# A change to a kernel

A Trainium2 kernel in raw Bass. Each change is traced through the code before it is run; then its result is given, and at the end why.

## The inputs

From the reference program:

~~~python
kernel_name = 'mk_xattn_ffn_d2_seqx_r4_8ab025'
~~~

The reference program's inputs, by name, type and shape:

~~~text
x: float32 [32, 112, 256]
ctx_1024: float32 [32, 375, 256]
L0_xattn_Wq: float32 [256, 1024]
L0_xattn_Wk: float32 [256, 1024]
L0_xattn_Wv: float32 [256, 1024]
L0_xattn_Wo: float32 [1024, 256]
L0_xattn_bo: float32 [256]
L0_ffn_w1: float32 [1024, 256]
L0_ffn_conv_w: float32 [1024, 1, 3]
L0_ffn_conv_b: float32 [1024]
L0_ffn_w2: float32 [256, 1024]
L1_xattn_Wq: float32 [256, 256]
L1_xattn_Wk: float32 [256, 256]
L1_xattn_Wv: float32 [256, 256]
L1_xattn_Wo: float32 [256, 256]
L1_xattn_q_norm_w: float32 [16]
L1_xattn_k_norm_w: float32 [16]
L1_ffn_w1: float32 [1024, 256]
L1_ffn_b1: float32 [1024]
L1_ffn_w2: float32 [256, 1024]
L1_ffn_b2: float32 [256]
~~~

## The kernel

This version passes the check below. Parts that the changes do not touch are left out, as marked.

~~~python
from contextlib import ExitStack
import numpy as np
import concourse.bass as bass
from concourse import mybir
F32 = mybir.dt.float32
F32R = mybir.dt.float32r
BF16 = mybir.dt.bfloat16
ALU = mybir.AluOpType
ACT = mybir.ActivationFunctionType
AX_X = mybir.AxisListType.X
P = 128
ROUND = 12582912.0
WHOLE = 8388608.0
LN_EPS = 1e-5
RMS_EPS = 1e-6
# ... lines 16 to 19 left out
class Steps:
# ... lines 21 to 28 left out
    def end(self):
        assert self.n == self.per, (self.n, self.per)
    def link(self, eng, ins):
        self.n += 1
        ins.then_inc(self.sem, 1)
        done = self.n if self.round is None else self.round * self.per + (self.base + self.n)
        eng.wait_ge(self.sem, done)
def xattn_ffn_kernel(nc, A, x3_dram, out):
    B, T, D = A["x"].shape
    S = A["ctx"].shape[1]
    INNER = A["wq0"].shape[1]
    F = A["f0w1T"].shape[1]
    H = 16
    DH0 = INNER // H
    DH1 = D // H
    DC = D // P
    IC = INNER // P
    FC = F // P
    KT = 3
    SK = S // KT
    SE = S + S % 2
    HT = 4
    assert SK * KT == S and SK <= P and IC == 8 and FC == 8 and DC == 2 and HT * T <= 512
    CH = 4
    NCH = B // CH
# ... lines 54 to 56 left out
    G = H
    PAIRS = H // 2
    HEADS1 = [8 * c + n for c in range(DC) for n in (0, 4, 2, 6, 1, 5, 3, 7)]
    with ExitStack() as ctx:
        def sb(name, shape, dt=F32):
            return ctx.enter_context(nc.sbuf_tensor(name, shape, dt))
        def sem(name):
            return ctx.enter_context(nc.semaphore(name))
        ps = ctx.enter_context(nc.psum_tensor("ps", [P, 4, 512], F32))
        pt = ctx.enter_context(nc.psum_tensor("pt", [P, 2, 512], F32))
        pa = ctx.enter_context(nc.psum_tensor("pa", [P, 2, 512], F32))
        pt_b0, pt_b1 = (pt[:, n, :].bitcast(BF16) for n in range(2))
        pa_b0 = pa[:, 0, :].bitcast(BF16)
        ident = sb("ident", [P, P])
        identb = sb("identb", [P, P], BF16)
        ones = sb("ones", [P, P])
        mask1 = sb("mask1", [P, 4])
# ... lines 74 to 83 left out
        wk0 = [sb(f"wk0_{n}", [P, DC, INNER], F32R) for n in ("hi", "lo")]
        wv0 = [sb(f"wv0_{n}", [P, DC, INNER], F32R) for n in ("hi", "lo")]
# ... lines 86 to 102 left out
        cT = [sb(f"cT_{n}", [P, DC, SE], F32R) for n in ("hi", "lo")]
# ... lines 104 to 109 left out
        x3_all = room[0:T, 0:B * D].rearrange("p (b d) -> p b d", b=B)
# ... lines 111 to 125 left out
        xn = sb("xn", [T, D])
# ... lines 127 to 131 left out
        am = sb("am", [T, 8])
# ... lines 133 to 141 left out
        qsq = hr[:, 0:D]
        q1b = sb("q1b", [T, D])
        qrs = sb("qrs", [T, 3, H])
        kT1 = sb("kT1", [P, DC, S])
        v1 = sb("v1", [SK, KT, H // 2, 4, DH1])
        q1 = q0_room[:, IC * T:IC * T + DC * 4 * T].rearrange("p (c m t) -> p c m t", c=DC, m=4)
        nmx = sb("nmx", [T, 2 * H])
        rsum = sb("rsum", [T, 2 * H])
# ... lines 150 to 159 left out
        scaled = flat(prob_first)[:, 0:CH * D].rearrange("p (c d) -> p c d", c=CH)
        outc = flat(probT)[0:T, 0:CH * D].rearrange("p (c d) -> p c d", c=CH)
        row_scale = flat(z)[0:T, 0:2 * B].rearrange("p (n b) -> p n b", n=2)
        x3n = hr[:, :].rearrange("p (c d) -> p c d", c=CH)
# ... lines 164 to 171 left out
        row2 = flat(th)[0:T, NCH * FC:NCH * FC + 2 * D].rearrange("p (n d) -> p n d", n=2)
        dg2 = flat(z)[:, 2 * B:2 * B + 2 * D].rearrange("p (n d) -> p n d", n=2)
        names = (
            "const_in wk0_in wv0_in wkv1_in f0w1_in f0w2_in late_in w_hi w_lo ident_ready zeros_ready "
            "wsum_ready wsum_done w_quant f1w1_in f1w2_in "
            "x_in ctx_in cT_ready cT_hi cT_lo k0_ready k0_sb v0_ready v0_sb var0 rstd0 xn0_ready xT0_ready xT0_sb "
            "q0_ready q0_sb xbo_ready scores maxed exped recip normed pT pT_even pT_odd pv o_sb wo_ready x1_ready "
            "var1 rstd1 xq_ready diag_ready xqT_ready rb_ready xqT_sb rb_sb kv1_ready kv1_sb h_ready h_sb conv0 "
            "conv_ready tanh_ready y_ready yT_ready am_ready hr_ready hq_ready hqT_ready hqT_sb ffn_ready x2_ready "
# ... lines 181 to 191 stand in the diff
        def pair_of(i, part):
            if part == OPENING:
# ... lines 194 to 202 stand in the diff
        def _(sp):
            def load_w(dst, src, name):
                sp.dma_start(dst, src).then_inc(s[name], 16)
            def load_ctx(k):
                sp.dma_start(ctok[:], A["ctx"][k].rearrange("(k p) d -> p k d", p=SK)).then_inc(s["ctx_in"], 16)
            def load_x(k):
                sp.dma_start(xin[:], A["x"][k]).then_inc(s["x_in"], 16)
            load_w(ident[:], A["ident"], "ident_ready")
# ... lines 211 to 219 left out
            sp.wait_ge(s["w_lo"], 1)
            load_w(stage[0][:, 0:DC * 2 * D], A["wkv1"].rearrange("(c p) n -> p c n", p=P), "wkv1_in")
            sp.wait_ge(s["w_lo"], 2)
# ... lines 223 to 228 left out
            sp.wait_ge(s["w_lo"], 3)
            load_w(stage[0][:], A["f0w2T"].rearrange("(c p) n -> p c n", p=P), "f0w2_in")
            sp.wait_ge(s["w_quant"], 1)
            load_w(stage[1][:], A["f1w1"].rearrange("(c p) n -> p c n", p=P), "f1w1_in")
            sp.wait_ge(s["w_quant"], 2)
            load_w(stage[0][:], A["f1w2"].rearrange("(c p) n -> p c n", p=P), "f1w2_in")
            def next_inputs(k):
                sp.wait_ge(s["cT_ready"], k * DC)
                load_ctx(k)
                sp.wait_ge(s["xn0_ready"], k)
                sp.wait_ge(s["xbo_ready"], k)
                load_x(k)
            def store_rows(b):
                sp.wait_ge(s["x3_ready"], b + 2)
                sp.dma_start(x3_dram[b], x3[:]).then_inc(s["x3_out"], 16)
# ... lines 244 to 249 left out
            def load_rows(first, end, name):
                sp.dma_start(x3_all[:, first:end, :], x3_rows[:, first:end, :]).then_inc(s[name], 16)
            sp.wait_ge(s["x3_out"], 16 * (B - 1) + 16)
            sp.wait_ge(s["pv"], at(0, CLOSING, B - 1))
            load_rows(0, EARLY, "x3_in")
            sp.wait_ge(s["k1T_ready"], B * DC)
            load_rows(EARLY, B - CH, "x3_in")
            store_rows(B - 1)
            sp.wait_ge(s["x3_out"], 16 * B + 16)
# ... lines 259 to 273 stand in the diff
                if loop:
                    pe.wait_ge(s["x3_ready"], k)
                for c, slot in ((0, 3), (1, 0)):
                    if loop and c == 1:
                        pe.wait_ge(s["kv1_sb"], k * KT - (KT - 1))
                    for t in range(KT):
                        last = pe.transpose(ps[:, slot, t * SK:(t + 1) * SK], ctok[:, t, c * P:(c + 1) * P],
                                            ident[0:SK, 0:SK])
                    last.then_inc(s["cT_ready"], 1)
            def k0_proj(k, pieces, loop):
                if 0 in pieces:
                    pe.wait_ge(s["cT_lo"], k * DC + DC)
                    if loop:
                        pe.wait_ge(s["kv1_sb"], k * KT)
# ... lines 288 to 304 stand in the diff
                for c in range(DC):
                    last = pe.transpose(ps[:, 0, c * T:(c + 1) * T], xn0[:, c * P:(c + 1) * P], ident[0:T, 0:T])
                last.then_inc(s["xT0_ready"], 1)
# ... lines 308 to 315 left out
            def scores(i, part, b):
                layer, p = pair_of(i, part)
                if part != OPENING or i >= 2:
                    pe.wait_ge(s["exped"], at(i - 1, part, b))
# ... lines 320 to 329 left out
            def turn(i, part, b):
                for n in range(2):
                    pe.wait_ge(s["normed"], 2 * at(i, part, b) + n + 1)
                    if part != OPENING or i >= 1:
                        pe.wait_ge(s["pT_odd" if n else "pT_even"], at(i, part, b))
# ... lines 335 to 338 left out
            def values0(i, part, b):
                p = pair_of(i, part)[1]
                pe.wait_ge(s["pT_even"], at(i + 1, part, b))
                pe.wait_ge(s["pT_odd"], at(i + 1, part, b))
# ... lines 343 to 349 left out
                last.then_inc(s["pv"], 1)
            def values1(i, part, b):
                p = pair_of(i, part)[1]
                pe.wait_ge(s["pT_even"], at(i + 2, part, b))
                pe.wait_ge(s["pT_odd"], at(i + 2, part, b))
# ... lines 355 to 362 left out
                last.then_inc(s["pv"], 2)
# ... lines 364 to 366 left out
            def wo1_product(b):
                pe.wait_ge(s["o_sb"], b * 3 + 3)
                for c in range(DC):
                    last = pe.matmul(ps[0:T, 3, 0:D], oT1[:, c, :], wo1[:, c, :], start=(c == 0), stop=(c == DC - 1))
                last.then_inc(s["wo1_ready"], 1)
            def wo0_product(b, half):
                pe.wait_ge(s["o_sb"], b * 3 + (half + 1))
                for j in range(HT * half, HT * half + HT):
# ... lines 375 to 380 stand in the diff
                    if part != OPENING and pair_of(i + AHEAD, part) == (1, HT):
                        pe.wait_ge(s["q1_sb_act"], b + 1)
# ... lines 383 to 395 stand in the diff
                    if i >= 3 and i % 2 == 1 and pair_of(i - 3, part)[0] == 0:
                        values0(i - 3, part, b)
                        values0(i - 2, part, b)
                    if i >= 3 and pair_of(i - 3, part) in ((1, 0), (1, 2), (1, 4), (1, 6)):
                        values1(i - 3, part, b)
                    if part != CLOSING and i >= count - 2:
                        k = 0 if part == OPENING else b + 1
                        if i == count - 2:
                            pe.wait_ge(s["exped"], at(count - 1, part, b))
                        kv1_proj(k, i - (count - 2))
                if part != CLOSING:
                    pe.wait_ge(s["exped"], at(count, part, b))
                    kv1_proj(k, 2)
                if part == MIDDLE:
                    wo1_product(b)
                turn(count - 1, part, b)
                if part == CLOSING:
                    values1(PAIRS - 2, part, b)
                    wo1_product(b)
                else:
                    values0(count - 2, part, b)
                    wo0_product(k, 0)
            def rest(b, last_batch):
                values0(G - 1, MIDDLE, b - 1)
                if not last_batch:
# ... lines 421 to 433 stand in the diff
                        last = pe.matmul(pt[:, j // HT, (j % HT) * T:(j % HT + 1) * T], f0w1[:, c, j * P:(j + 1) * P],
                                         xqT[:, c, :], start=(c == 0), stop=(c == DC - 1))
                    if j % HT == HT - 1:
                        last.then_inc(s["h_ready"], 1)
# ... lines 438 to 443 stand in the diff
                    last = pe.transpose(pa[0:T, j // HT, (j % HT) * P:(j % HT + 1) * P], th[:, j, :], ident[:])
                    if j % HT == HT - 1:
# ... lines 446 to 452 stand in the diff
                        pe.wait_ge(s["hq_ready"], b * 2 + (j // HT + 1))
                    last = pe.transpose((pt_b0, pt_b1)[j // HT][:, (j % HT) * T:(j % HT + 1) * T],
# ... lines 455 to 475 left out
                if not last_batch:
                    pe.wait_ge(s["q0_sb"], b * 2 + 3)
                    scores(0, MIDDLE, b)
                pe.wait_ge(s["k1T_sb"], b * DC + DC)
                pe.wait_ge(s["xn2T_sb"], b + 1)
                for c in range(DC):
                    last = pe.matmul(pa[0:T, 0, 0:D], xn2T[:, c, :], wq1[:, c, :], start=(c == 0), stop=(c == DC - 1))
# ... lines 483 to 498 stand in the diff
                        scores(i, CLOSING, b)
            def weight_sum(n):
                pe.wait_ge(s["wsum_ready"], n + 1)
                pe.matmul(pt[:, 0, n:n + 1], ones[:], wmean[:, n:n + 1], start=True, stop=True)\
# ... lines 503 to 522 left out
            pe.wait_ge(s["k0_sb"], IC)
# ... lines 524 to 545 left out
            pe.transpose(pt[0:1, 0, 0:T], t8[0:T, 0, 0:1], ident[0:T, 0:T]).then_inc(s["g_ready"], 1)
            pe.wait_ge(s["g_used"], 2)
            pe.matmul(pt[:, 1, 0:1], ones[0:1, :], t8[0:1, 1, 0:1], start=True, stop=True).then_inc(s["g_ready"], 1)
# ... lines 549 to 555 left out
            def transpose_rows(c):
# ... lines 557 to 562 left out
                last.then_inc(s["xq3T_ready"], 1)
            transpose_rows(0)
            for c in range(NCH):
                pe.wait_ge(s["xq3T_sb"], c + 2)
                for i in range(4):
                    u = c * 4 + i
                    if u >= 3:
                        pe.wait_ge(s["hA_max"], u)
# ... lines 571 to 574 left out
            pe.transpose(pt[0:1, 0, 0:P], t8[:, 2, 0:1], ident[:]).then_inc(s["g_ready"], 1)
            pe.wait_ge(s["g_used"], 4)
            pe.matmul(pt[:, 1, 0:1], ones[0:1, :], t8[0:1, 3, 0:1], start=True, stop=True).then_inc(s["g_ready"], 1)
            def hidden_again(c, i):
                u = c * 4 + i
                if u >= 2:
                    pe.wait_ge(s["hB_relu"], 2 * u - 2)
                hidden(c, i, hidden_b[u % 2]).then_inc(s["hB_ready"], 1)
            def second(c, n):
                if n == 0:
                    pe.wait_ge(s["hB_q"], c * 4 + 6)
                if n % 2 == 0:
                    pe.wait_ge(s["o3_scaled"], c * 2 + (n // 2 + 1))
                dst = (pt if n < 2 else pa)[0:T, n % 2, 0:D]
# ... lines 589 to 591 left out
                if n % 2 == 1:
                    last.then_inc(s["o3_ready"], 1)
# ... lines 594 to 596 left out
            pe.wait_ge(s["row_sb"], 1)
            for n in range(2):
                last = pe.matmul(pa[0:T, n, 0:D], ones[:, 0:T], dg2[:, n, :], start=True, stop=True)
            last.then_inc(s["row_ready"], 1)
            pe.wait_ge(s["row_sb"], 2)
# ... lines 602 to 609 left out
        def _(act):
            def copy(dst, src):
                return act.activation(dst, src, ACT.Copy)
            def ctx_hi(k):
                for c, slot in ((0, 3), (1, 0)):
                    act.wait_ge(s["cT_ready"], k * DC + (c + 1))
                    copy(cT[0][:, c, 0:S], ps[:, slot, 0:S]).then_inc(s["cT_hi"], 1)
            def k0_copy(k, pieces):
                for j in pieces:
                    act.wait_ge(s["k0_ready"], k * IC + (j + 1))
                    copy(kT0[:, j, 0:S], ps[:, (j + 1) % 4, 0:S]).then_inc(s["k0_sb"], 1)
            def x0_copy(k):
                act.wait_ge(s["xT0_ready"], k + 1)
                copy(xn0T[:], ps[:, 0, 0:DC * T].rearrange("p (c t) -> p c t", c=DC)).then_inc(s["xT0_sb"], 1)
            def v0_copy(k, pieces):
                for i in pieces:
                    act.wait_ge(s["v0_ready"], k * 6 + (i + 1))
                    copy(v0[0:SK, i // 2, (i % 2) * 512:(i % 2 + 1) * 512], v0_bank(i))\
                        .then_inc(s["v0_sb"], 1)
            def turned(i, part, b):
                act.wait_ge(s["pT"], 2 * at(i, part, b) + 1)
                copy(probT[:, 2 * (i % 4), :, :], pt[0:SK, 0, 0:KT * T].rearrange("p (k t) -> p k t", k=KT))\
                    .then_inc(s["pT_even"], 1)
            def exps(i, part, b):
                layer, p = pair_of(i, part)
                act.wait_ge(s["maxed"], at(i + 1, part, b))
                if layer == 1 and p % 2 == 0:
                    act.wait_ge(s["q1_rstd"], b * 4 + (p // 2 + 1))
                if part != OPENING or i >= 4:
                    act.wait_ge(s["pT"], 2 * at(i - 3, part, b))
                for n in range(2):
                    g = layer * H + 2 * p + n
                    h = HEADS1[2 * p + n]
                    scale = 1.0 if layer == 0 else qrs[:, 2, h:h + 1]
                    ins = act.activation(prob(i, n), ps[0:T, 2 * (i % 2) + n, 0:S], ACT.Exp, bias=nmx[:, g:g + 1],
                                         scale=scale, accum_out=rsum[:, g:g + 1])
                ins.then_inc(s["exped"], 1)
            def kv1_copy(b, t):
                act.wait_ge(s["kv1_ready"], b * KT + (t + 1))
                copy(k1[:, t, :], ps[0:SK, t, 0:D])
                act.activation(k1a[:, t, :], ps[0:SK, t, 0:D], ACT.Square)
                copy(v1[:, t, :, 0:4:3, :], ps[0:SK, t, D:2 * D].rearrange("p (j o e) -> p j o e", o=2, e=DH1))\
                    .then_inc(s["kv1_sb"], 1)
            def attention(part, b):
# ... lines 654 to 660 stand in the diff
                        copy(oT[:, 0:HT, :], pa[:, 0, 0:HT * T].rearrange("p (j t) -> p j t", j=HT))\
                            .then_inc(s["o_sb"], 1)
                    if i >= 1:
# ... lines 664 to 669 stand in the diff
                if part != CLOSING:
                    kv1_copy(k, 2)
                    act.wait_ge(s["pv"], at(count, part, b))
# ... lines 673 to 680 stand in the diff
                    ctx_hi(b + 1)
                    k0_copy(b + 1, range(0, 4))
                act.wait_ge(s["xqT_ready"], b + 1)
                copy(xqT[:], pt_b0[:, 0:DC * T].rearrange("p (c t) -> p c t", c=DC)).then_inc(s["xqT_sb"], 1)
                act.wait_ge(s["rb_ready"], b + 1)
                copy(rb[:], pa[:, 1, 0:T]).then_inc(s["rb_sb"], 1)
                if not last_batch:
                    k0_copy(b + 1, [4])
                for j in range(FC):
                    if j % HT == 0:
                        act.wait_ge(s["h_sb"], b * 2 + (j // HT + 1))
                    act.activation(z[:, j, :], hp[:, j, 0:T], ACT.Identity, bias=convb[:, j:j + 1],
                                   scale=convw[:, j, 0:1]).then_inc(s["conv0"], 1)
# ... lines 694 to 705 left out
                act.activation(hr[:, F // 2:F], pa[0:T, 1, :], ACT.Copy, scale=am[:, 4:5]).then_inc(s["hr_ready"], 1)
# ... lines 707 to 712 left out
                for c in range(DC):
                    act.wait_ge(s["k1T_ready"], b * DC + (c + 1))
                    copy(kT1[:, c, :], pa[:, c, 0:S]).then_inc(s["k1T_sb"], 1)
                if not last_batch:
                    v0_copy(b + 1, [3])
                act.wait_ge(s["xn2T_ready"], b + 1)
                copy(xn2T[:], pt[:, 0, 0:DC * T].rearrange("p (c t) -> p c t", c=DC)).then_inc(s["xn2T_sb"], 1)
                if not last_batch:
                    exps(0, MIDDLE, b)
                act.wait_ge(s["q1_ready"], b + 1)
                act.wait_ge(s["q1_rope"], b + 1)
# ... lines 724 to 737 stand in the diff
                act.wait_ge(s[arrived], 16)
                copy(flat(dst[0], F32R), src).then_inc(s["w_hi"], 1)
                if n == 0:
# ... lines 741 to 767 left out
            def centre(c):
                for n in range(CH):
                    row = x3_all[:, bass.ds(c * CH + n, 1), :].rearrange("p a d -> p (a d)")
                    act.activation(x3n[:, n, :], row, ACT.Relu,
                                   bias=row_scale[:, 1, bass.ds(c * CH + n, 1)],
                                   scale=row_scale[:, 0, bass.ds(c * CH + n, 1)]).then_inc(s["xn3_ready"], 1)
            def xqT3_copy(c):
                act.wait_ge(s["xq3T_ready"], c + 1)
# ... lines 776 to 786 left out
            act.wait_ge(s["xq3_ready"], NCH - 1)
# ... lines 788 to 790 left out
            def relu(c, i):
                u = c * 4 + i
                act.wait_ge(s["hB_ready"], u + 1)
                if u >= 4:
                    act.wait_ge(s["hB_q"], u - 1)
                for f in range(2):
                    n = 2 * i + f
                    act.activation(hrel[u % 4][:, f, :], hidden_b[u % 2][:, f, :], ACT.Relu,
                                   bias=t8[:, 5, n:n + 1], scale=t8[:, 4, n:n + 1]).then_inc(s["hB_relu"], 1)
            for i in range(4):
                relu(0, i)
            act.wait_ge(s["row_ready"], 1)
            copy(row2[:], pa[0:T, 0:2, 0:D]).then_inc(s["row_sb"], 1)
# ... lines 804 to 807 left out
        def _(dve):
            step = Steps(s["dve_steps"], DVE_STEPS)
            def link(ins):
                step.link(dve, ins)
# ... lines 812 to 830 left out
            def turned(i, part, b):
                dve.wait_ge(s["pT"], 2 * at(i, part, b) + 2)
# ... lines 833 to 835 left out
            def row_max(i, part, b):
                layer, p = pair_of(i, part)
                g = layer * H + 2 * p
                dve.wait_ge(s["scores"], at(i + 1, part, b))
                top = dve.tensor_reduce(nmx[:, g:g + 2], ps[0:T, 2 * (i % 2):2 * (i % 2) + 2, 0:S], AX_X, ALU.max,
                                        negate=True)
                if layer == 1:
# ... lines 843 to 845 left out
                    for n in range(2):
                        h = HEADS1[2 * p + n]
                        top = dve.tensor_scalar(nmx[:, g + n:g + n + 1], nmx[:, g + n:g + n + 1], qrs[:, 2, h:h + 1],
                                                None, ALU.mult)
                top.then_inc(s["maxed"], 1)
            def row_sum(i, part, b):
                layer, p = pair_of(i, part)
# ... lines 853 to 858 stand in the diff
                                  AX_X, ALU.add).then_inc(s["k1_sq"], 1)
            def quantise(dst, src, tmp, n, eps):
                link(dve.tensor_reduce(am[:, n:n + 1], src, AX_X, ALU.max, apply_absolute_value=True))
                link(dve.tensor_scalar(am[:, n:n + 1], am[:, n:n + 1], eps, 1.0 / 127.0, ALU.max, ALU.mult))
                link(dve.reciprocal(am[:, n + 1:n + 2], am[:, n:n + 1]))
                link(dve.tensor_scalar(tmp, src, am[:, n + 1:n + 2], ROUND, ALU.mult, ALU.add))
                return dve.tensor_scalar(dst, tmp, ROUND, 127.0, ALU.subtract, ALU.min)
# ... lines 866 to 883 left out
            def x3_step(n, b):
                if n == 0:
                    dve.wait_ge(s["wo1_ready"], b + 1)
                    dve.wait_ge(s["x3_out"], b * 16 + 16)
                    dve.tensor_tensor(x3[:], ps[0:T, 3, 0:D], x2[:], ALU.add).then_inc(s["x3_ready"], 1)
# ... lines 889 to 896 left out
                else:
                    link(dve.tensor_copy(mr[:, bass.ds(b, 1), :].rearrange("p a c -> p (a c)"), st[:, 3, 0:2]))
            def attention(part, b):
                count = G if part == MIDDLE else PAIRS
                k = 0 if part == OPENING else b + 1
                for i in range(count):
                    if part == OPENING and i in (2, 4, 6):
# ... lines 904 to 911 stand in the diff
                    k1_squares(k, 0)
                    k1_squares(k, 1)
                turned(count - 1, part, b)
                if part != CLOSING:
                    k1_squares(k, 2)
                    dve.wait_ge(s["k1_sq"], k * KT + KT)
                    dve.tensor_scalar(krs[:, 1, :], krs[:, 0, :], 1.0 / DH1, RMS_EPS, ALU.mult, ALU.add)\
                        .then_inc(s["k1_var"], 1)
                if part == MIDDLE:
                    for n in range(5):
                        x3_step(n, b)
            def scales(n, part):
# ... lines 924 to 934 left out
                else:
                    dve.tensor_scalar(wnat[n], w, ROUND, ROUND, ALU.add, ALU.subtract).then_inc(s["dve_end"], 1)
            def rest(b, last_batch):
# ... lines 938 to 948 left out
                dve.tensor_tensor(x1[:], pa[0:T, 0, 0:D], xbo[:], ALU.add).then_inc(s["x1_ready"], 1)
# ... lines 950 to 952 left out
                quantise(xq[:], xn[:], xr[:], 0, A8_EPS).then_inc(s["xq_ready"], 1)
                link(dve.tensor_scalar(am[:, 2:3], am[:, 0:1], wmean[0:T, 2:3], None, ALU.mult))
                dve.tensor_scalar(diag[:], ident[0:T, 0:T], am[:, 2:3], None, ALU.mult).then_inc(s["diag_ready"], 1)
                dve.wait_ge(s["rb_sb"], b + 1)
                for n in range(2):
                    dve.wait_ge(s["h_ready"], b * 2 + (n + 1))
                    dve.tensor_tensor(hp[:, HT * n:HT * n + HT, 1:T + 1],
                                      pt[:, n, 0:HT * T].rearrange("p (j t) -> p j t", j=HT),
                                      rb[:].unsqueeze(1).to_broadcast([P, HT, T]), ALU.mult).then_inc(s["h_sb"], 1)
# ... lines 962 to 965 left out
                for n in range(2):
                    for tap in (1, 2):
                        for j in range(HT * n, HT * n + HT):
                            if tap == 1:
                                dve.wait_ge(s["conv0"], b * FC + (j + 1))
                            ins = dve.scalar_tensor_tensor(z[:, j, :], hp[:, j, tap:tap + T], convw[:, j, tap:tap + 1],
# ... lines 972 to 974 left out
                        else:
                            ins.then_inc(s["conv_ready"], 1)
                for n in range(2):
                    dve.wait_ge(s["tanh_ready"], b * 2 + (n + 1))
                    half = slice(HT * n * T, (HT * n + HT) * T)
                    dve.scalar_tensor_tensor(flat(th)[:, half], flat(th)[:, half], 1.0, flat(z)[:, half], ALU.add,
                                             ALU.mult).then_inc(s["y_ready"], 1)
                for n, m in ((0, 3), (1, 6)):
                    dve.wait_ge(s["yT_ready"], b * 2 + (n + 1))
                    ins = dve.tensor_reduce(am[:, m:m + 1], pa[0:T, n, :], AX_X, ALU.max, apply_absolute_value=True)
                    if n == 0:
                        link(ins)
                        ins = dve.tensor_scalar(am[:, m:m + 1], am[:, m:m + 1], 2 * A8_EPS, None, ALU.max)
                link(ins)
                link(dve.tensor_scalar(am[:, 3:4], am[:, 3:4], am[:, 6:7], 1.0 / 127.0, ALU.max, ALU.mult))
                dve.reciprocal(am[:, 4:5], am[:, 3:4]).then_inc(s["am_ready"], 1)
# ... lines 991 to 995 left out
                dve.tensor_scalar(hq[:, hi], hr[:, hi], ROUND, ROUND, ALU.add, ALU.subtract).then_inc(s["hq_ready"], 1)
# ... lines 997 to 1006 left out
                normalise(xn[:], x2[:], 2, b).then_inc(s["xn2_ready"], 1)
# ... lines 1008 to 1013 left out
                dve.tensor_tensor(q1b[:].rearrange("p (h e) -> p h e", h=H),
                                  pa[0:T, 0, 0:D].rearrange("p (h e) -> p h e", h=H),
                                  ropq[:, 0:1, :].to_broadcast([T, H, DH1]), ALU.mult)
                q = pa[0:T, 0, 0:D].rearrange("p (h o e) -> p h o e", h=H, o=2)
                sin = ropq[:, 1:2, :].rearrange("p a (o e) -> p a o e", o=2)
                link(dve.tensor_tensor(xr[:].rearrange("p (h o e) -> p h o e", h=H, o=2), q[:, :, ::-1, :],
                                       sin.to_broadcast([T, H, 2, DH1 // 2]), ALU.mult))
# ... lines 1021 to 1036 stand in the diff
            dve.memset(ones[:], 1.0)
            dve.memset(cT[0][:].bitcast(F32), 0.0)
            dve.memset(cT[1][:].bitcast(F32), 0.0)
# ... lines 1040 to 1051 stand in the diff
            dve.wait_ge(s["w_hi"], 1)
            dve.tensor_tensor(flat(wk0[1], F32R), stage[0][:], flat(wk0[0]), ALU.subtract).then_inc(s["w_lo"], 1)
            ctx_lo(0)
            dve.wait_ge(s["w_hi"], 2)
            dve.tensor_tensor(flat(wv0[1], F32R), stage[1][:], flat(wv0[0]), ALU.subtract).then_inc(s["w_lo"], 1)
# ... lines 1057 to 1092 left out
            dve.tensor_scalar(mr[:, B - 1:B, 1], mr[:, B - 1:B, 1], LN_EPS, None, ALU.add).then_inc(s["dve_end"], 1)
# ... lines 1094 to 1097 left out
            dve.tensor_reduce(t8[0:T, 0, 0:1], mx3[:], AX_X, ALU.max).then_inc(s["g_used"], 1)
# ... lines 1099 to 1131 left out
            def round_rows(c):
                dve.wait_ge(s["xn3_ready"], c * CH + CH)
                dve.tensor_scalar(xq3, x3n, ROUND, ROUND, ALU.add, ALU.subtract).then_inc(s["xq3_ready"], 1)
            def largest(c, i):
                dve.wait_ge(s["hA_ready"], c * 4 + (i + 1))
                dve.tensor_reduce(mxh[:, c, 2 * i:2 * i + 2], hidden_a[(c * 4 + i) % 3], AX_X, ALU.max)\
                    .then_inc(s["hA_max"], 1)
# ... lines 1139 to 1150 stand in the diff
            hm = t8[:, 8, 0:FC]
            link(dve.tensor_reduce(hm, mxh.rearrange("p c f -> p f c"), AX_X, ALU.max))
            link(dve.tensor_tensor(hm, hm, t8[:, 4, 0:FC], ALU.mult))
            link(dve.tensor_tensor(hm, hm, t8[:, 5, 0:FC], ALU.add))
            link(dve.tensor_reduce(t8[:, 9, 0:1], hm, AX_X, ALU.max))
            dve.tensor_scalar(t8[:, 2, 0:1], t8[:, 9, 0:1], 0.0, None, ALU.max).then_inc(s["g_used"], 1)
            spread(1)
            link(dve.tensor_scalar(t8[:, 14, 0:1], pt[:, 1, 0:1], U8_EPS, 1.0 / 255.0, ALU.max, ALU.mult))
# ... lines 1159 to 1163 left out
            def round_hidden(c, i):
                u = c * 4 + i
                dve.wait_ge(s["hB_relu"], 2 * u + 2)
                if c >= 2:
                    dve.wait_ge(s["o3_ready"], 2 * c - 2)
                dve.tensor_scalar(hq3[c % 2 * 2 + i // 2][:, i % 2 * 2:i % 2 * 2 + 2, :], hrel[u % 4], ROUND, ROUND, ALU.add, ALU.subtract)\
# ... lines 1170 to 1176 stand in the diff
            round_hidden(0, 0)
            link(bias_signed(ss2, DC, bq2))
            round_hidden(0, 1)
            for n, src in ((0, ss2), (1, bq2)):
                for d in range(DC):
                    last = dve.tensor_scalar(dg2[:, n, d * P:(d + 1) * P], ident[:], src[:, d:d + 1], None, ALU.mult)
            last.then_inc(s["row_sb"], 1)
            round_hidden(0, 2)
            round_hidden(0, 3)
            dve.wait_ge(s["row_sb"], 2)
# ... lines 1187 to 1193 left out
        def _(pool):
# ... lines 1195 to 1199 left out
            def add_bias(k):
                pool.wait_ge(s["x_in"], k * 16 + 16)
                pool.tensor_tensor(xbo[:], xin[:], bo[:], ALU.add).then_inc(s["xbo_ready"], 1)
            def attention(part, b, first, end):
                for i in range(first, end):
                    layer, p = pair_of(i, part)
                    pool.wait_ge(s["recip"], at(i + 1, part, b))
                    for n in range(2):
                        g = layer * H + 2 * p + n
                        pool.tensor_tensor(prob(i, n), prob(i, n), rinv[:, g:g + 1].to_broadcast([T, S]),
                                           ALU.mult).then_inc(s["normed"], 1)
            def rest(b, last_batch):
# ... lines 1212 to 1215 left out
                for t in range(KT):
# ... lines 1217 to 1219 left out
                    for e, o in ((lo, hi), (hi, lo)):
                        ins = pool.tensor_tensor(heads(k1a[:, t, :], e), heads(k1[:, t, :], o),
# ... lines 1222 to 1233 left out
                if not last_batch:
                    pool.wait_ge(s["x1_ready"], b + 1)
                    add_bias(b + 1)
                if last_batch:
                    pool.wait_ge(s["dve_end"], 1)
                    pool.tensor_tensor(mr[:, 0:B - 1, 1], mr[:, 0:B - 1, 1], nhalf[0:T, 0:B - 1], ALU.pow)\
# ... lines 1240 to 1259 stand in the diff
            add_bias(0)
            attention(OPENING, 0, 0, PAIRS)
            with pool.Fori(0, B - 1) as b:
                rest(b, False)
                step.end()
            rest(B - 1, True)
            pool.wait_ge(s["dve_end"], 4)
            pool.tensor_tensor(mr[:, B - 1:B, 1], mr[:, B - 1:B, 1], nhalf[0:T, 0:1], ALU.pow).then_inc(s["rstd3"], 1)
            pool.wait_ge(s["row_sb"], 2)
            pool.wait_ge(s["xq3_ready"], NCH)
# ... lines 1270 to 1282 stand in the diff
    ang = positions.astype(f)[:, None] * freqs[None, :]
    cos, sin = np.cos(ang).astype(f), np.sin(ang).astype(f)
    return np.stack([np.concatenate([cos, cos], -1), np.concatenate([-sin, sin], -1)], 1)
def kernel(x, ctx_1024, L0_xattn_Wq, L0_xattn_Wk, L0_xattn_Wv, L0_xattn_Wo, L0_xattn_bo, L0_ffn_w1, L0_ffn_conv_w,
# ... lines 1287 to 1290 left out
    B, T, D = x.shape
    S = ctx_1024.shape[1]
    F = L0_ffn_w1.shape[0]
    H, KT = 16, 3
    DH0, DH1 = L0_xattn_Wq.shape[1] // H, D // H
# ... lines 1296 to 1330 left out
~~~

## The check

Each version is built for the chip and then run in the instruction-level simulator with its race detector on. The run must end, and the outputs must be finite and agree with the reference within bounds. A version can fail by a data race, a semaphore race, a deadlock, NaN or inf, wrong values, a read of memory that it has not written, or a refusal by the build. The simulator fills memory that was never written with NaN and refuses most reads of bytes that still belong to an earlier tile.

## Change 1, to the kernel above

~~~diff
--- before.py
+++ after.py
@@ -181,11 +181,12 @@
             "var2 rstd2 xn2_ready xn2T_ready xn2T_sb q1_ready q1_sq q1_var q1_rstd q1_rope q1T_ready q1_sb q1_sb_act "
             "k1_sq k1_var k1_rope k1T_ready k1T_sb wo1_ready x3_ready x3_out dve_steps pool_steps "
             "dve_end wT_ready wT_sb rstd3 g_ready g_used x3_in x3_last scales3 xn3_ready xq3_ready xq3T_ready xq3T_sb hA_ready "
-            "hA_max row_ready row_sb hB_ready hB_relu hB_q o3_ready o3_scaled x3b_ready o3_sum o3_out"
+            "hA_max row_ready row_sb hB_ready hB_relu hB_q o3_ready o3_scaled x3b_ready o3_sum o3_low o3_high"
         ).split()
         s = {n: sem(n) for n in names}
         block = ctx.enter_context(nc.Block())
         AHEAD = 2
+        LEAD = 4
         def v0_bank(i):
             return (ps[0:SK, 1, :], ps[0:SK, 2, :], ps[0:SK, 3, :], ps[0:SK, 3, :], pt[0:SK, 1, :], pa[0:SK, 0, :])[i]
         OPENING, MIDDLE, CLOSING = range(3)
@@ -194,9 +195,9 @@
                 return 0, i
             if part == CLOSING:
                 return 1, i
-            if i < AHEAD:
+            if i < LEAD:
                 return 0, i
-            return (1, i - AHEAD) if i < AHEAD + PAIRS else (0, i - PAIRS)
+            return (1, i - LEAD) if i < LEAD + PAIRS else (0, i - PAIRS)
         def at(i, part, b):
             return i if part == OPENING else b * G + (PAIRS + i)
         @block.sync
@@ -259,15 +260,18 @@
             load_rows(B - CH, B, "x3_last")
             out_rows = out.rearrange("(c n) t d -> c t n d", n=CH)
             with sp.Fori(0, NCH) as c:
-                sp.wait_ge(s["o3_sum"], c + 2)
-                sp.dma_start(out_rows[c], outc).then_inc(s["o3_out"], 16)
-            sp.wait_ge(s["o3_out"], 16 * NCH + 16)
+                for n in range(2):
+                    sp.wait_ge(s["o3_sum"], c * 2 + (n + 3))
+                    sp.dma_start(out_rows[c][:, 2 * n:2 * n + 2, :], outc[:, 2 * n:2 * n + 2, :])\
+                        .then_inc(s[("o3_low", "o3_high")[n]], 16)
+            sp.wait_ge(s["o3_low"], 16 * NCH + 16)
+            sp.wait_ge(s["o3_high"], 16 * NCH + 16)
         @block.tensor
         def _(pe):
-            def exact3(dst, left, right, more=None):
-                terms = [(l, r, c) for l, r in ((1, 0), (0, 1), (0, 0)) for c in range(DC)]
-                for n, (l, r, c) in enumerate(terms):
-                    last = pe.matmul(dst, left(l, c), right(r, c), start=(n == 0), stop=(n == len(terms) - 1))
+            TERMS = [(l, r, c) for l, r in ((1, 0), (0, 1), (0, 0)) for c in range(DC)]
+            def exact3(dst, left, right, first=0, end=len(TERMS)):
+                for n, (l, r, c) in list(enumerate(TERMS))[first:end]:
+                    last = pe.matmul(dst, left(l, c), right(r, c), start=(n == 0), stop=(n == len(TERMS) - 1))
                 return last
             def ctx_transpose(k, loop):
                 pe.wait_ge(s["ctx_in"], k * 16 + 16)
@@ -288,17 +292,21 @@
                 for j in pieces:
                     if j >= 4:
                         pe.wait_ge(s["k0_sb"], k * IC + (j - 3))
-                    exact3(ps[:, (j + 1) % 4, 0:SE], lambda l, c: wk0[l][:, c, j * P:(j + 1) * P],
-                           lambda r, c: cT[r][:, c, :]).then_inc(s["k0_ready"], 1)
+                    k0_terms(j).then_inc(s["k0_ready"], 1)
+            def k0_terms(j, first=0, end=len(TERMS)):
+                return exact3(ps[:, (j + 1) % 4, 0:SE], lambda l, c: wk0[l][:, c, j * P:(j + 1) * P],
+                              lambda r, c: cT[r][:, c, :], first, end)
             def v0_proj(k, pieces):
                 for i in pieces:
                     if i < 3:
                         pe.wait_ge(s["k0_sb"], k * IC + (i + 5))
                     elif i == 3:
                         pe.wait_ge(s["v0_sb"], k * 6 + 3)
-                    t, half = i // 2, i % 2
-                    exact3(v0_bank(i), lambda l, c: cT[l][:, c, t * SK:(t + 1) * SK],
-                           lambda r, c: wv0[r][:, c, half * 512:(half + 1) * 512]).then_inc(s["v0_ready"], 1)
+                    v0_terms(i).then_inc(s["v0_ready"], 1)
+            def v0_terms(i, first=0, end=len(TERMS)):
+                t, half = i // 2, i % 2
+                return exact3(v0_bank(i), lambda l, c: cT[l][:, c, t * SK:(t + 1) * SK],
+                              lambda r, c: wv0[r][:, c, half * 512:(half + 1) * 512], first, end)
             def x0_transpose(k):
                 pe.wait_ge(s["k0_sb"], k * IC + IC)
                 pe.wait_ge(s["xn0_ready"], k + 1)
@@ -375,6 +383,11 @@
                     last = pe.matmul(pa[0:T, 0, 0:D], oT[:, j, :], wo0[:, j, :], start=(j == 0), stop=(j == IC - 1))
                 if half == 1:
                     last.then_inc(s["wo_ready"], 1)
+            def query_turn(b):
+                pe.wait_ge(s["q1_rope"], b + 1)
+                for c in range(DC):
+                    last = pe.transpose((pt[:, 0], pa[:, 1])[c][:, 0:T], q1b[:, c * P:(c + 1) * P], ident[0:T, 0:T])
+                last.then_inc(s["q1T_ready"], 1)
             def attention(part, b):
                 count = G if part == MIDDLE else PAIRS
                 for i in range(count):
@@ -383,13 +396,15 @@
                     if i + AHEAD < count:
                         scores(i + AHEAD, part, b)
                     if part == MIDDLE and i == 0:
+                        query_turn(b)
                         pe.wait_ge(s["q1_sq"], b + 1)
                         v0_proj(b + 1, [5])
                     if part == MIDDLE and i == 1:
+                        pe.wait_ge(s["q1_sb"], b + 1)
                         pe.wait_ge(s["v0_sb"], b * 6 + 11)
                     if i >= 1:
                         turn(i - 1, part, b)
-                    if part == MIDDLE and i == AHEAD + 1:
+                    if part == MIDDLE and i == 3:
                         pe.wait_ge(s["v0_sb"], b * 6 + 12)
                     if part == MIDDLE and pair_of(i - 3, part) == (0, HT):
                         pe.wait_ge(s["o_sb"], b * 3 + 3)
@@ -421,13 +436,17 @@
                     ctx_transpose(b + 1, True)
                 wo0_product(b, 1)
                 if not last_batch:
-                    k0_proj(b + 1, range(0, 5), True)
+                    k0_proj(b + 1, range(0, 4), True)
+                    pe.wait_ge(s["k0_sb"], b * IC + (IC + 1))
+                    k0_terms(4, 0, 3)
                 pe.wait_ge(s["xq_ready"], b + 1)
                 for c in range(DC):
                     last = pe.transpose(pt_b0[:, c * T:(c + 1) * T], xq[:, c * P:(c + 1) * P], identb[0:T, 0:T])
                 last.then_inc(s["xqT_ready"], 1)
                 pe.wait_ge(s["diag_ready"], b + 1)
                 pe.matmul(pa[:, 1, 0:T], ones[0:T, :], diag[:], start=True, stop=True).then_inc(s["rb_ready"], 1)
+                if not last_batch:
+                    k0_terms(4, 3).then_inc(s["k0_ready"], 1)
                 pe.wait_ge(s["xqT_sb"], b + 1)
                 for j in range(FC):
                     for c in range(DC):
@@ -438,6 +457,8 @@
                 if not last_batch:
                     k0_proj(b + 1, [5, 6, 7], True)
                     v0_proj(b + 1, [0, 1])
+                    pe.wait_ge(s["k0_sb"], b * IC + (IC + 7))
+                    v0_terms(2, 0, 2)
                 for j in range(FC):
                     if j % HT == 0:
                         pe.wait_ge(s["y_ready"], b * 2 + (j // HT + 1))
@@ -446,7 +467,7 @@
                         last.then_inc(s["yT_ready"], 1)
                 if not last_batch:
                     x0_transpose(b + 1)
-                    v0_proj(b + 1, [2])
+                    v0_terms(2, 2).then_inc(s["v0_ready"], 1)
                     q0_proj(b + 1, 0)
                 for j in range(FC):
                     if j % HT == 0:
@@ -483,16 +504,11 @@
                 last.then_inc(s["q1_ready"], 1)
                 if not last_batch:
                     v0_proj(b + 1, [4])
-                pe.wait_ge(s["q1_rope"], b + 1)
-                for c in range(DC):
-                    last = pe.transpose((pt[:, 0], pa[:, 1])[c][:, 0:T], q1b[:, c * P:(c + 1) * P], ident[0:T, 0:T])
-                last.then_inc(s["q1T_ready"], 1)
-                if not last_batch:
                     pe.wait_ge(s["v0_sb"], b * 6 + 10)
                     pe.wait_ge(s["q0_sb"], b * 2 + 4)
                     scores(1, MIDDLE, b)
-                    pe.wait_ge(s["q1_sb"], b + 1)
                 else:
+                    query_turn(b)
                     pe.wait_ge(s["x3_ready"], b + 1)
                     pe.wait_ge(s["q1_sb"], b + 1)
                     for i in range(AHEAD):
@@ -654,7 +670,7 @@
                 count = G if part == MIDDLE else PAIRS
                 k = 0 if part == OPENING else b + 1
                 for i in range(count):
-                    if part == MIDDLE and i == AHEAD + PAIRS + 2:
+                    if part == MIDDLE and i == LEAD + PAIRS + 2:
                         o1_copy(part, b)
                     if part != CLOSING and i == count - 2:
                         act.wait_ge(s["pv"], at(count - HT, part, b))
@@ -664,6 +680,10 @@
                         turned(i - 1, part, b)
                     if i + AHEAD < count:
                         exps(i + AHEAD, part, b)
+                        if part == MIDDLE and i == 0:
+                            v0_copy(b + 1, [5])
+                        if part == MIDDLE and i == 2:
+                            query_copies(b)
                     elif part != CLOSING:
                         kv1_copy(k, i - (count - 2))
                 turned(count - 1, part, b)
@@ -673,8 +693,13 @@
                     copy(oT[:, HT:IC, :], pa[:, 1, 0:HT * T].rearrange("p (j t) -> p j t", j=HT)).then_inc(s["o_sb"], 1)
                 else:
                     o1_copy(part, b)
+            def query_copies(b):
+                act.wait_ge(s["q1T_ready"], b + 1)
+                for m in range(4):
+                    ins = act.activation(q1[:, 1, m, :], pa[:, 1, 0:T], ACT.Copy, scale=mask1[:, m:m + 1])
+                ins.then_inc(s["q1_sb_act"], 1)
             def o1_copy(part, b):
-                act.wait_ge(s["pv"], at(PAIRS + (AHEAD if part == MIDDLE else 0), part, b))
+                act.wait_ge(s["pv"], at(PAIRS + (LEAD if part == MIDDLE else 0), part, b))
                 copy(oT1[:], pa[:, 1, 0:DC * T].rearrange("p (j t) -> p j t", j=DC)).then_inc(s["o_sb"], 1)
             def rest(b, last_batch):
                 if not last_batch:
@@ -724,14 +749,10 @@
                 act.activation(qsq, pa[0:T, 0, 0:D], ACT.Square).then_inc(s["q1_sq"], 1)
                 if not last_batch:
                     v0_copy(b + 1, [4])
-                act.wait_ge(s["q1T_ready"], b + 1)
-                for m in range(4):
-                    ins = act.activation(q1[:, 1, m, :], pa[:, 1, 0:T], ACT.Copy, scale=mask1[:, m:m + 1])
-                ins.then_inc(s["q1_sb_act"], 1)
                 if not last_batch:
                     exps(1, MIDDLE, b)
-                    v0_copy(b + 1, [5])
                 else:
+                    query_copies(b)
                     for i in range(AHEAD):
                         exps(i, CLOSING, b)
             for n, (dst, src, arrived) in enumerate(((wk0, stage[0][:], "wk0_in"), (wv0, stage[1][:], "wv0_in"))):
@@ -853,6 +874,15 @@
                 g = layer * H + 2 * p
                 dve.wait_ge(s["exped"], at(i + 1, part, b))
                 dve.reciprocal(rinv[:, g:g + 2], rsum[:, g:g + 2]).then_inc(s["recip"], 1)
+            def query_masks(b):
+                dve.wait_ge(s["q1T_ready"], b + 1)
+                dve.tensor_tensor(q1[:, 0, :, :], pt[:, 0, 0:T].unsqueeze(1).to_broadcast([P, 4, T]),
+                                  mask1[:].unsqueeze(2).to_broadcast([P, 4, T]), ALU.mult).then_inc(s["q1_sb"], 1)
+            def query_squares(b):
+                dve.wait_ge(s["q1_sq"], b + 1)
+                link(dve.tensor_reduce(qrs[:, 0, :], qsq.rearrange("p (h e) -> p h e", e=DH1), AX_X, ALU.add))
+                dve.tensor_scalar(qrs[:, 1, :], qrs[:, 0, :], 1.0 / DH1, RMS_EPS, ALU.mult, ALU.add)\
+                    .then_inc(s["q1_var"], 1)
             def k1_squares(b, t):
                 dve.wait_ge(s["kv1_sb"], b * KT + (t + 1))
                 dve.tensor_reduce(krs[:, 0, t * H:(t + 1) * H], k1a[:, t, :].rearrange("p (h e) -> p h e", e=DH1),
@@ -904,8 +934,12 @@
                         ternary(1, i // 2 + 1)
                     if i + AHEAD < count:
                         row_max(i + AHEAD, part, b)
+                    if part == MIDDLE and i == 0:
+                        query_masks(b)
                     if i + 1 < count:
                         row_sum(i + 1, part, b)
+                    if part == MIDDLE and i == 0:
+                        query_squares(b)
                     if i >= 1:
                         turned(i - 1, part, b)
                 if part != CLOSING:
@@ -1021,16 +1055,10 @@
                 dve.tensor_tensor(q1b[:], q1b[:], xr[:], ALU.add).then_inc(s["q1_rope"], 1)
                 if not last_batch:
                     row_sum(0, MIDDLE, b)
-                dve.wait_ge(s["q1T_ready"], b + 1)
-                dve.tensor_tensor(q1[:, 0, :, :], pt[:, 0, 0:T].unsqueeze(1).to_broadcast([P, 4, T]),
-                                  mask1[:].unsqueeze(2).to_broadcast([P, 4, T]), ALU.mult).then_inc(s["q1_sb"], 1)
-                if not last_batch:
                     row_max(1, MIDDLE, b)
-                dve.wait_ge(s["q1_sq"], b + 1)
-                link(dve.tensor_reduce(qrs[:, 0, :], qsq.rearrange("p (h e) -> p h e", e=DH1), AX_X, ALU.add))
-                dve.tensor_scalar(qrs[:, 1, :], qrs[:, 0, :], 1.0 / DH1, RMS_EPS, ALU.mult, ALU.add)\
-                    .then_inc(s["q1_var"], 1)
-                if last_batch:
+                else:
+                    query_masks(b)
+                    query_squares(b)
                     for i in range(AHEAD):
                         row_max(i, CLOSING, b)
                     row_sum(0, CLOSING, b)
@@ -1040,12 +1068,13 @@
             dve.memset(hp[:], 0.0)
             dve.memset(x3[:], 0.0).then_inc(s["x3_out"], 16)
             dve.memset(xr[:], 0.0).then_inc(s["x3_ready"], 1)
-            dve.memset(am[:], 0.0).then_inc(s["o3_out"], 16)
+            dve.memset(am[:], 0.0).then_inc(s["o3_low"], 16)
+            dve.memset(xn[:], 0.0).then_inc(s["o3_high"], 16)
             dve.memset(lneps[:], LN_EPS).then_inc(s["xq3T_sb"], 1)
             dve.memset(diag[:], 0.0).then_inc(s["hA_max"], 2)
             dve.memset(rb[:], 0.0).then_inc(s["hB_q"], 2)
             dve.memset(mx3[:], 0.0).then_inc(s["o3_scaled"], 2)
-            dve.memset(rsum[:], 0.0).then_inc(s["o3_sum"], 1)
+            dve.memset(rsum[:], 0.0).then_inc(s["o3_sum"], 2)
             dve.memset(v1[:], 0.0)
             dve.memset(nhalf[:], -0.5).then_inc(s["zeros_ready"], 1)
             dve.wait_ge(s["zeros_ready"], 1)
@@ -1139,12 +1168,16 @@
             round_rows(0)
             link(dve.tensor_scalar(t8[:, 4, 0:FC], t8[:, 6, 0:FC], t8[:, 13, 0:1], None, ALU.mult))
             link(bias(t8[:, 4, 0:FC], f1b1[:], FC, t8[:, 5, 0:FC]))
+            def next_rows(c):
+                dve.wait_ge(s["xq3T_ready"], c + 1)
+                round_rows(c + 1)
             for c in range(NCH):
+                if 0 < c < NCH - 1:
+                    next_rows(c)
                 largest(c, 0)
                 largest(c, 1)
-                if c < NCH - 1:
-                    dve.wait_ge(s["xq3T_ready"], c + 1)
-                    round_rows(c + 1)
+                if c == 0:
+                    next_rows(c)
                 largest(c, 2)
                 largest(c, 3)
             dve.wait_ge(s["hA_max"], 4 * NCH + 2)
@@ -1170,7 +1203,8 @@
                     .then_inc(s["hB_q"], 1)
             def scale_out(c, n):
                 dve.wait_ge(s["o3_ready"], 2 * c + (n + 1))
-                dve.wait_ge(s["o3_sum"], c + 1)
+                if c >= 1:
+                    dve.wait_ge(s["o3_sum"], 2 * c + (n + 1))
                 dve.tensor_tensor(scaled[:, 2 * n:2 * n + 2, :], (pt, pa)[n][0:T, :, 0:D],
                                   row2[:, 0:1, :].to_broadcast([T, 2, D]), ALU.mult).then_inc(s["o3_scaled"], 1)
             bias_whole(ss2, f1b2[:], DC)
@@ -1240,20 +1274,26 @@
                         .then_inc(s["rstd3"], 1)
                 inverse_root(2, b)
                 if not last_batch:
-                    attention(MIDDLE, b, 0, 1)
+                    attention(MIDDLE, b, 0, 2)
                 pool.wait_ge(s["q1_var"], b + 1)
                 def query_root(n):
                     part = slice(8 * (n // 2) + n % 2, 8 * (n // 2) + 8, 2)
                     pool.tensor_tensor(qrs[:, 2, part], qrs[:, 1, part], nhalf[0:T, 0:4], ALU.pow)\
                         .then_inc(s["q1_rstd"], 1)
                 part = CLOSING if last_batch else MIDDLE
-                for n in range(2):
-                    query_root(n)
-                attention(part, b, 1 if part == MIDDLE else 0, 2)
-                query_root(2)
-                attention(part, b, 2, 3)
-                query_root(3)
-                attention(part, b, 3, G if part == MIDDLE else PAIRS)
+                if part == MIDDLE:
+                    for n in range(4):
+                        query_root(n)
+                        attention(part, b, n + 2, n + 3)
+                    attention(part, b, 6, G)
+                else:
+                    query_root(0)
+                    query_root(1)
+                    attention(part, b, 0, 2)
+                    query_root(2)
+                    attention(part, b, 2, 3)
+                    query_root(3)
+                    attention(part, b, 3, PAIRS)
             pool.wait_ge(s["zeros_ready"], 1)
             inverse_root(0, 0)
             pool.wait_ge(s["const_in"], 144)
@@ -1270,13 +1310,16 @@
             pool.wait_ge(s["x3_in"], 32)
             pool.wait_ge(s["x3_last"], 16)
             with pool.Fori(0, NCH) as c:
-                pool.wait_ge(s["o3_sum"], c + 1)
-                pool.tensor_tensor(x3n, x3_all[:, bass.ds(c * CH, CH), :],
-                                   row2[:, 1:2, :].to_broadcast([T, CH, D]), ALU.add).then_inc(s["x3b_ready"], 1)
-                pool.wait_ge(s["x3b_ready"], c + 1)
-                pool.wait_ge(s["o3_scaled"], c * 2 + 4)
-                pool.wait_ge(s["o3_out"], c * 16 + 16)
-                pool.tensor_tensor(outc, scaled, x3n, ALU.add).then_inc(s["o3_sum"], 1)
+                for n in range(2):
+                    half = slice(2 * n, 2 * n + 2)
+                    pool.wait_ge(s["o3_sum"], c * 2 + (n + 1))
+                    pool.tensor_tensor(x3n[:, half, :], x3_all[:, bass.ds(c * CH + 2 * n, 2), :],
+                                       row2[:, 1:2, :].to_broadcast([T, 2, D]), ALU.add).then_inc(s["x3b_ready"], 1)
+                    pool.wait_ge(s["x3b_ready"], c * 2 + (n + 1))
+                    pool.wait_ge(s["o3_scaled"], c * 2 + (n + 3))
+                    pool.wait_ge(s[("o3_low", "o3_high")[n]], c * 16 + 16)
+                    pool.tensor_tensor(outc[:, half, :], scaled[:, half, :], x3n[:, half, :], ALU.add)\
+                        .then_inc(s["o3_sum"], 1)
 def _rope_table(theta, positions, width):
     f = np.float32
     freqs = np.power(f(theta), -np.arange(0, width, 2, dtype=f) / f(width)).astype(f)
~~~

### Trace

1. Hunks, in order.
 - Names: `o3_out` becomes `o3_low`, `o3_high`; `LEAD = 4` is added.
 - `pair_of`: MIDDLE order becomes layer 0 pairs 0-3, layer 1 pairs 0-7, layer 0 pairs 4-7.
 - Sync: two output DMAs per chunk.
 - `exact3` takes a term range; `k0_terms` and `v0_terms` are added. k0 piece 4 (ps bank 1) and v0 piece 2 (ps bank 3) are split.
 - PE: `query_turn` (pt bank 0, pa bank 1) moves into attention i=0; the `q1_sb` wait moves to i=1.
 - ACT: `o1_copy` moves to i=14, `v0_copy [5]` to i=0, `query_copies` to i=2.
 - DVE: `query_masks` and `query_squares` move to i=0; memset initial counts change; `next_rows` is reordered; `scale_out` waits change.
 - Pool: query roots are interleaved differently; the final sum goes by halves.

2. Order of values. Does LEAD=4 still cover each pair once? At odd i, PE runs: i=3 values0(0,1); i=5 values0(2,3); i=7, 9, 11, 13 values1 at 4, 6, 8, 10, since `pair_of(i - 3)` is (1,0), (1,2), (1,4), (1,6); i=15 values0(12,13); then 14; then 15 in `rest`. `values1(4)` at i=7 waits `at(i + 2)`, six turned pairs, and `turn(5)` was issued at i=6. `values1(10)` at i=13 needs twelve, and `turn(11)` ran at i=12. Complete.

3. probT slots are `i % 4`. `turned(4)` rewrites slot 0 after `turn(4)` at PE i=5, behind values0(0) at i=3. `turned(6)` follows `turn(6)` at i=7, behind values0(2) at i=5. `turned(14)` follows values1(10) at i=13. The Trainium skill (TensorE page) states that MATMULs start and complete in program order, so the pT increment covers the reader.

4. o_sb numbering. Opening gives 1 and 2. For MIDDLE b=0, ACT at i=14 runs `o1_copy`, waiting pv `at(12)`, giving 3. The low oT copy then gives 4 and the high copy later gives 5. PE at i=15 waits `b * 3 + 3` = 3 before values0(12) overwrites pa bank 1. Twelve pv counts are exactly four layer-0 pairs and eight layer-1 pairs. `wo0_product(1, 0)` waits 4. Could ACT at i=14 block PE at i=13? values1(10) needs `turned(11)`, done at ACT and DVE i=12, and scores(15) needs exps through 13 or 14, issued at ACT i=11 or 12. No cycle. `kv1_copy` overwrites v1 only after pv 12, past the last values1.

5. `query_turn` at i=0. q1b is finished by `q1_rope`, which it waits for. Its destination pt bank 0 was last read by the xn2T copy, and `xn2T_sb` was waited. Its pa bank 1 was read by the kT1 copy, and `k1T_sb` was waited. ACT may read pt bank 1 for v0 piece 4, a different bank. v0 piece 5 writes pa bank 0 after both `q1_rope` and `q1_sq`, covering the DVE and ACT readers of the q1 product.

6. When are those banks reused? `turn(0)` at i=1 follows `q1_sb >= b+1` (DVE has read pt bank 0) and `v0_sb >= b*6+11` (pt bank 1). pa bank 0 is reused at i=3 after `v0_sb >= b*6+12`. pa bank 1 is reused by values1 at i=7, after the i=6 wait `q1_sb_act >= b+1`, where `pair_of(8) == (1, 4)`. Layer-1 scores begin with scores(4) at PE i=2, after the q1_sb wait at i=1; scores(2) and (3) are now layer 0 and do not read q1.

7. Can engines wait in a ring at the start of MIDDLE? PE `rest` issues scores(1) without q1. DVE does row_sum(0), row_max(1); ACT does exps(1). PE i=0: scores(2), query_turn, v0 piece 5. DVE i=0: row_max(2), query_masks, row_sum(1), query_squares. ACT i=0: exps(2), then v0_copy 5. Pool normalises 0 and 1, needing only recip 1 and 2, and DVE makes recip 2 before `q1_var`. Then query_root(0). DVE row_max(4) at i=2 needs root 0; row_max(6) at i=4 needs root 1, which follows Pool pair 2 (row_sum(2) at DVE i=1); row_max(8) at i=6 needs root 2, after pair 3; row_max(10) at i=8 needs root 3, after pair 4. No ring. The exact DVE wait on `q1_rstd` is left out; Pool runs earlier than any of these trips under the per-pair count that ACT's printed `exps` uses.

8. qsq lies in hr. DVE now reads it at i=0 of attention. ACT next writes hr in the next `rest`, with scale `am[:, 4:5]`, which DVE's later `am_ready` produces. DVE link counts: two links... correction: `query_squares` has one link, moved from `rest` to attention. It still runs once per MIDDLE trip (attention holds `x3_step` links of the same Steps) and once in the last rest. The `step.end()` of DVE is left out.

9. Last batch: PE runs query_turn, then waits x3_ready and q1_sb before scores. ACT runs query_copies before exps. DVE runs masks, squares, row_max. Pool does roots 0, 1, then pairs 0 and 1, as before.

10. Split k0 piece 4. The wait `b*IC + IC+1` equals `k*IC + (j-3)` with k=b+1, j=4, so piece 0 has left bank 1. Term 0 carries start; terms 1-5, the whole second half among them, do not. Between them PE writes pt bank 0 and pa bank 1 only, so by the Trainium skill (PSUM page) no `first_mm` clears ps bank 1's bits. ACT copies 0-3, then xqT, rb, then 4, matching k0_ready order.

11. Split v0 piece 2, ps bank 3. The wait `b*IC+IC+7` means k0 piece 6, whose bank (7 % 4) is 3, has been copied. Between halves PE writes pa banks 0 and 1 and ps bank 0. The wait now comes before yT. Could ACT copy piece 6 only after `am_ready`, which needs yT? The unchanged v0 piece 1 already needs k0_sb 6 (piece 5) before yT, so ACT copies that early; where piece 6 is copied is left out. No printed line makes a ring.

12. Output counts. o3_sum starts at 2. Pool (c,n) adds to reach 2c+n+3; sync waits `c*2+(n+3)`. Pool's rewrite of the x3n half waits 2c+n+1, its own read of (c-1,n). o3_scaled starts at 2, so (c,n) gives 2c+n+3, the value Pool waits for. DVE rewrites `scaled` after 2c+n+1, Pool's (c-1,n). At c=0 the dropped wait of 1 was met by the initial memset and ordered no reader. Last c=NCH-1: low and high both end at 16*NCH+16. Pool waits `c*16+16` per half, so DMA (c-1,n) has finished in full. One semaphore per half keeps the two in-flight DMAs from filling each other's count, the hazard the Trainium skill (DMA page) describes. `memset(xn)` precedes every use and stays within [T, D].

13. `next_rows(c)` before `largest(c,0)` for c>=1 waits `xq3T_ready` c+1, meaning transpose_rows(c). PE issues that within loop trip c-1, whose hidden units need hA_max at most 4c-1. With initial 2, DVE has 4c+2 by then. c=0 keeps its old-style late place. The xq3 rewrite stays behind its PE reader. ACT `centre` placement is left out, but it does not depend on `largest(c, 0)` in any printed line.

14. Forecast: no fault found. The riskiest new access is values1 overwriting pa bank 1 beside ACT's late `query_copies`, closed by `pe.wait_ge(s["q1_sb_act"], b + 1)` at i=6. The remaining doubt is the unprinted place of the ACT copy of k0 piece 6. The version is expected to pass.

Verdict before the run: it passes the check (chance of passing: 84 in 100).

### Result

The version passed the check. It also gave the right result on a Trainium2 chip.

## Why change 1 passed

A near version failed with a semaphore race:

~~~text
SemaphoreRace: Pool (I-4497) waits for semaphore $216 o3_out >= 48, which can be met by SP (I-141) (incremented it to 48) and also by SP (I-149) (incremented it to 64): on hardware the wait may pass after either.
~~~

From that version to this one:

~~~diff
--- before.py
+++ after.py
@@ -182,5 +182,5 @@
             "k1_sq k1_var k1_rope k1T_ready k1T_sb wo1_ready x3_ready x3_out dve_steps pool_steps "
             "dve_end wT_ready wT_sb rstd3 g_ready g_used x3_in x3_last scales3 xn3_ready xq3_ready xq3T_ready xq3T_sb hA_ready "
-            "hA_max row_ready row_sb hB_ready hB_relu hB_q o3_ready o3_scaled x3b_ready o3_sum o3_out"
+            "hA_max row_ready row_sb hB_ready hB_relu hB_q o3_ready o3_scaled x3b_ready o3_sum o3_low o3_high"
         ).split()
         s = {n: sem(n) for n in names}
@@ -263,6 +263,8 @@
                 for n in range(2):
                     sp.wait_ge(s["o3_sum"], c * 2 + (n + 3))
-                    sp.dma_start(out_rows[c][:, 2 * n:2 * n + 2, :], outc[:, 2 * n:2 * n + 2, :]).then_inc(s["o3_out"], 16)
-            sp.wait_ge(s["o3_out"], 32 * NCH + 32)
+                    sp.dma_start(out_rows[c][:, 2 * n:2 * n + 2, :], outc[:, 2 * n:2 * n + 2, :])\
+                        .then_inc(s[("o3_low", "o3_high")[n]], 16)
+            sp.wait_ge(s["o3_low"], 16 * NCH + 16)
+            sp.wait_ge(s["o3_high"], 16 * NCH + 16)
         @block.tensor
         def _(pe):
@@ -1067,5 +1069,6 @@
             dve.memset(x3[:], 0.0).then_inc(s["x3_out"], 16)
             dve.memset(xr[:], 0.0).then_inc(s["x3_ready"], 1)
-            dve.memset(am[:], 0.0).then_inc(s["o3_out"], 32)
+            dve.memset(am[:], 0.0).then_inc(s["o3_low"], 16)
+            dve.memset(xn[:], 0.0).then_inc(s["o3_high"], 16)
             dve.memset(lneps[:], LN_EPS).then_inc(s["xq3T_sb"], 1)
             dve.memset(diag[:], 0.0).then_inc(s["hA_max"], 2)
@@ -1315,5 +1318,5 @@
                     pool.wait_ge(s["x3b_ready"], c * 2 + (n + 1))
                     pool.wait_ge(s["o3_scaled"], c * 2 + (n + 3))
-                    pool.wait_ge(s["o3_out"], c * 32 + (16 * n + 16))
+                    pool.wait_ge(s[("o3_low", "o3_high")[n]], c * 16 + 16)
                     pool.tensor_tensor(outc[:, half, :], scaled[:, half, :], x3n[:, half, :], ALU.add)\
                         .then_inc(s["o3_sum"], 1)
~~~

The easiest place to break was the completion count of the split output stores. Sync now issues two DMAs per chunk, and both can be in flight together.

In the near version both incremented `o3_out`, which started at 32, so the first trip's low store took it to 48 and its high store to 64. Pool's wait `c * 32 + (16 * n + 16)` is 48 at c=1, n=0. The message names exactly that wait and those two SP increments.

The Trainium skill's DMA page gives the rule: up to 16 SDMA engines post their increments separately, so two DMAs in flight on one semaphore can fill each other's count. Pool could then overwrite the low half of `outc` while its store is still reading.

In this version `s[("o3_low", "o3_high")[n]]` gives each half its own count. Each starts at 16, and the first store takes it to 32. Pool's `c * 16 + 16` at c=1 is 32. The next store of that half cannot be issued sooner: sync waits for `o3_sum` at `c * 2 + (n + 3)`, which Pool reaches only after that wait. So each semaphore has one store in flight at a time. The end waits, `16 * NCH + 16` on each, are the full counts.

The trace in hindsight. The forecast was right. Step 12 decided it: it recounted both semaphores and gave the shared-count hazard as the reason for one per half. Step 14 ranked `values1` over pa bank 1 as the riskiest access, while the near run broke at the stores step 12 had closed. Steps 7, 8, 11 and 13 leaned on left-out lines: the DVE wait on `q1_rstd`, the DVE `step.end()`, the ACT copy of k0 piece 6, and the places of `centre` and of PE's later `transpose_rows` calls (step 13 states the latter as fact, though no printed line shows it). The simulator pass settles that none of these deadlocks or races there; the chip run gave the right result.

To carry over. When one DMA store is split into two that can be in flight together, check every wait on their completion: each increment that the wait does not count must be ordered after the wait or after the increments that it counts. Here a semaphore per half gives that, with the next store of a half issued only after the wait on the previous one.
